# A change to a kernel

A Trainium2 kernel in raw Bass. Each change is traced through the code before it is run; then its result is given, and at the end why.

## The inputs

From the reference program:

~~~python
kernel_name = 'mk_xattn_ffn_d4_seqx_r8_f6e894'
~~~

The reference program's inputs, by name, type and shape:

~~~text
x: float32 [128, 64, 128]
ctx_1024: float32 [128, 64, 128]
mask_SxS2_bk1: bool [64, 64]
L0_xattn_Wq: float32 [128, 128]
L0_xattn_Wk: float32 [128, 128]
L0_xattn_Wv: float32 [128, 128]
L0_xattn_gru_wih: float32 [384, 128]
L0_xattn_gru_whh: float32 [384, 128]
L0_xattn_gru_bih: float32 [384]
L0_xattn_gru_bhh: float32 [384]
L0_xattn_slot_norm_w: float32 [128]
L0_xattn_input_norm_w: float32 [128]
L0_ffn_w_red: float32 [128, 16]
L0_ffn_wg: float32 [8, 16]
L0_ffn_w1: float32 [8, 128, 512]
L0_ffn_b1: float32 [8, 512]
L0_ffn_w2: float32 [8, 512, 128]
L0_ffn_b2: float32 [8, 128]
L1_xattn_Wq: float32 [128, 128]
L1_xattn_Wk: float32 [128, 128]
L1_xattn_Wv: float32 [128, 128]
L1_xattn_Wo: float32 [128, 128]
L1_xattn_q_norm_w: float32 [8]
L1_xattn_k_norm_w: float32 [8]
L1_ffn_gate_W: float32 [128, 4]
L1_ffn_gate_b: float32 [4]
L1_ffn_W1: float32 [4, 128, 128]
L1_ffn_b1: float32 [4, 128]
L1_ffn_g1: float32 [4, 128]
L1_ffn_be1: float32 [4, 128]
L1_ffn_W2: float32 [4, 128, 128]
L1_ffn_b2: float32 [4, 128]
L1_ffn_g2: float32 [4, 128]
L1_ffn_be2: float32 [4, 128]
L2_xattn_W_q: float32 [128, 128]
L2_xattn_b_q: float32 [128]
L2_xattn_W_k: float32 [128, 128]
L2_xattn_b_k: float32 [128]
L2_xattn_W_v: float32 [128, 128]
L2_xattn_b_v: float32 [128]
L2_xattn_W_o: float32 [128, 128]
L2_xattn_b_o: float32 [128]
L2_ffn_router_W: float32 [128, 8]
L2_ffn_router_b: float32 [8]
L2_ffn_W1: float32 [8, 128, 512]
L2_ffn_b1: float32 [8, 512]
L2_ffn_W2: float32 [8, 512, 128]
L2_ffn_b2: float32 [8, 128]
L3_xattn_Wq: float32 [128, 128]
L3_xattn_bq: float32 [128]
L3_xattn_Wk: float32 [128, 128]
L3_xattn_bk: float32 [128]
L3_xattn_Wv: float32 [128, 128]
L3_xattn_bv: float32 [128]
L3_ffn_gate_w: float32 [8, 128]
L3_ffn_gate_b: float32 [8]
L3_ffn_w1: float32 [8, 512, 128]
L3_ffn_b1: float32 [8, 512]
L3_ffn_w2: float32 [8, 128, 512]
L3_ffn_b2: float32 [8, 128]
~~~

## The kernel

This version passes the check below. Parts that the changes do not touch are left out, as marked.

~~~python
from contextlib import ExitStack
import numpy as np
import concourse.bass as bass
from concourse import mybir
F32 = mybir.dt.float32
I32 = mybir.dt.int32
U8 = mybir.dt.uint8
ALU = mybir.AluOpType
ACT = mybir.ActivationFunctionType
AX = mybir.AxisListType
D = 128
TOKENS = 8192
NT = 4
GROUP = NT * D
GROUPS = TOKENS // GROUP
S = 64
# ... lines 17 to 42 left out
def slot_attention(nc, c, x_in, ctx_in, x_out):
# ... lines 44 to 46 left out
    with ExitStack() as ctx:
# ... lines 48 to 63 left out
        h, cT, kT = (m.sb(n, [D, U, GROUP]) for n in ("h", "cT", "kT"))
# ... lines 65 to 75 left out
        bank = m.psum("bank", [D, U, 4, GROUP])
# ... lines 77 to 160 left out
        def _(act):
            act.wait_ge(prep_mm, 1)
            act.wait_ge(weights_in, 16 * LOADS)
            nc.scalar.activation(keyT[:], bank[:, 0, 0, :D], ACT.Copy, scale=w_in[:]).then_inc(prep_set, 1)
            nc.scalar.activation(val3[:], bank[:, 0, 1, :3 * D], ACT.Copy, scale=w_in[:]).then_inc(prep_set, 1)
# ... lines 166 to 173 left out
            def turn(i):
                for u in range(U):
                    act.wait_ge(s["turned_c"], i * U + u + 1)
                    nc.scalar.activation(cT[:, u], bank[:, u, 1], ACT.Copy).then_inc(s["cT_done"], 1)
                for u in range(U):
                    act.wait_ge(s["turned_x"], i * U + u + 1)
                    nc.scalar.activation(h[:, u], bank[:, u, 0], ACT.Copy).then_inc(s["hT_done"], 1)
                for u in range(U):
                    square(i, 0, u)
                for u in range(U):
                    k = i * U + u + 1
                    act.wait_ge(s["keys_mm"], k)
                    nc.scalar.activation(kT[:, u], bank[:, u, 2], ACT.Copy, scale=k_scale[:]).then_inc(s["kT_done"], 1)
                for u in range(U):
                    for t, b in enumerate((3, 2, 3, 2)):
                        act.wait_ge(s["v3_mm"], (i * U + u) * NT + t + 1)
                        nc.scalar.activation(v3[:, u, t], bank[:, u, b, :3 * D], ACT.Copy).then_inc(s["v3_done"], 1)
                for r in range(ROUNDS):
# ... lines 192 to 194 left out
                    for u in range(U):
                        k = (i * ROUNDS + r) * U + u + 1
                        act.wait_ge(s["r_row_mm"], k)
                        nc.scalar.activation(r_row[:, u], bank[:, u, 0, :NT * S], ACT.Copy).then_inc(s["r_row_done"], 1)
                    for u in range(U):
                        act.wait_ge(s["hn_mm"], (i * ROUNDS + r) * U + u + 1)
                        nc.scalar.activation(hn[:, u], bank[:, u, 3], ACT.Identity, scale=0.5, bias=half_b[:, 2:3]).then_inc(s["hn_done"], 1)
# ... lines 202 to 205 left out
                    for u in range(U):
                        k = (i * ROUNDS + r) * U + u + 1
                        act.wait_ge(s["r_mm"], k)
                        nc.scalar.activation(tr[:, u], bank[:, u, 0], ACT.Tanh, scale=0.5, bias=half_b[:, 0:1]).then_inc(s["r_done"], 1)
                        act.wait_ge(s["z_mm"], k)
                        nc.scalar.activation(tz[:, u], bank[:, u, 1], ACT.Tanh, scale=0.5, bias=half_b[:, 1:2]).then_inc(s["tz_done"], 1)
                        act.wait_ge(s["tz_done"], k)
                        nc.scalar.activation(z[:, u], tz[:, u], ACT.Identity, scale=0.5, bias=half[:]).then_inc(s["z_done"], 1)
                        nc.scalar.activation(z_rest[:, u], tz[:, u], ACT.Identity, scale=-0.5, bias=half[:]).then_inc(s["z_rest_done"], 1)
                    for u in range(U):
                        k = (i * ROUNDS + r) * U + u + 1
                        act.wait_ge(s["n_in_done"], k)
                        nc.scalar.activation(n[:, u], n_in[:, u], ACT.Tanh, bias=bih[:, 2:3]).then_inc(s["n_done"], 1)
# ... lines 219 to 313 left out
        def _(pe):
# ... lines 315 to 321 left out
            def open_round(i, r):
                for u in range(U):
# ... lines 324 to 329 left out
                    for t in range(NT):
                        c_ = slice(t * D, (t + 1) * D)
                        last = nc.tensor.matmul(bank[:, u, 1, c_], kT[:, u, c_], h[:, u, c_], start=True, stop=True)
# ... lines 333 to 335 left out
            def turn(i):
# ... lines 337 to 351 left out
                for u in range(U):
                    for t, b in enumerate((3, 2, 3, 2)):
# ... lines 354 to 387 left out
E = 8
# ... lines 389 to 414 left out
def route(nc, c, ph, x_in, gate, xe, prob_out, table_out, weighted):
    with ExitStack() as ctx:
        m = Space(nc, ctx, ph)
        T, N = R_TILES, TOKENS // D
        ident, ones, before = m.sb("ident", [D, D]), m.sb("ones", [D, D]), m.sb("before", [D, D])
# ... lines 420 to 452 left out
        def _(sp):
# ... lines 454 to 459 left out
            bias = c["zero_row"][0:1, :E] if gate == "cosine" else gate[1]
            sp.dma_start(gb[:], bias.broadcast_to([D, E])).then_inc(weights_in, 16)
# ... lines 462 to 505 left out
        def _(act):
# ... lines 507 to 509 left out
            for i in range(R_STEPS):
                for g in range(T // 4):
                    act.wait_ge(s["turned"], i * (T // 4) + g + 1)
                    nc.scalar.activation(xnT[:, i % 2, g * 4 * D:(g + 1) * 4 * D], pT[:, g], ACT.Copy).then_inc(s["xnT_done"], 1)
# ... lines 514 to 518 left out
        def _(dve):
# ... lines 520 to 593 left out
            NS = TOKENS // SLOT
# ... lines 595 to 647 left out
def experts(nc, c, ph, xe, table_in, w, ye, gelu):
# ... lines 649 to 652 left out
    with ExitStack() as ctx:
# ... lines 654 to 696 left out
        def _(act):
            def copy_turned(k, u):
                act.wait_ge(s["turned"], k + 1)
                nc.scalar.activation(xT[:, u], pX[:, u, :SLOT], ACT.Copy).then_inc(s["xT_done"], 1)
            def turn(i, last=False):
                for r in range(RING):
                    k, u = i * RING + r, r % 2
                    act.wait_ge(w1_in[r], 32 * (i + 1))
                    for f in range(F):
# ... lines 706 to 708 left out
                        if gelu:
                            nc.scalar.activation(h[:, u, f], pH[:, u, f], ACT.Gelu, bias=b1[:, r, f:f + 1]).then_inc(s["act_done"], 1)
                        else:
                            nc.scalar.activation(h[:, u, f], pH[:, u, f], ACT.Relu, bias=b1[:, r, f:f + 1]).then_inc(s["act_done"], 1)
# ... lines 713 to 773 left out
HD = D // H
B = GROUP // S
def attention(nc, c, ph, layer, x_in, ctx_in, w, x_out, combined):
    own_keys = layer == 3
    NS = 2 if own_keys else 1
# ... lines 779 to 782 left out
    rope = layer == 1
    project = layer != 3
    TURN = 3 if layer == 2 else 2
    ROPE = TURN + 3
    VALUES = 6 if rope else 5
    with ExitStack() as ctx:
# ... lines 789 to 798 left out
        kT = m.sb("kT", [D, 2, NS, GROUP])
# ... lines 800 to 805 left out
        front = m.psum("front", [D, 2, GROUP])
# ... lines 807 to 813 left out
        if not rope:
            bq, bk, bv = m.sb("bq", [D, 1]), m.sb("bk", [D, 1]), m.sb("bv", [D, D])
            loads += [(bq[:], w["bq"]), (bk[:], w["bk"]), (bv[:], w["bv"].broadcast_to([D, D]))]
# ... lines 817 to 820 left out
        if rope:
# ... lines 822 to 824 left out
            loads += [(tab[:], c["rope"])]
            for k, v in enumerate(w["norm"]):
# ... lines 827 to 837 left out
        s = {k: m.sem(k) for k in (
            "stats_done parts_done mean_done power_done rstd_done norm_done turned_x turned_c xT_done cT_done twice_done "
            "q_mm k_mm q_done k_done own_k_mm own_k_done v_mm v_done masked scores_mm kept negated max_done shifted exp_done "
            "turned_e pt_done pv_mm rden_done normed fin_turned aT_done fin_mm fin_added new_done "
            "q_sq k_sq ssq_done ssqeps_done sqrt_done rr_done qk_scaled swapped cosed roped turned_q turned_k").split()}
# ... lines 843 to 868 left out
                sp.dma_start(c_raw[:], rows(ctx_in, j * GROUP)).then_inc(c_loaded, 16)
            def store(j):
                sp.wait_ge(s["new_done"], j + 1)
                sp.dma_start(rows(x_out, j * GROUP), x_new[:]).then_inc(saved, 16)
            load(0, 0)
            def slot(j, p, b, more):
                if b == 0 and more and combined:
                    sp.wait_ge(y_used, j + 1)
                    load(j + 1, 1 - p)
                if b == 1 and project and not at_start(j):
                    store(j - 1)
                if b == 1 and more and not combined:
                    load(j + 1, 1 - p)
                if b == B - 1 and not project:
                    store(j)
            schedule(sp, slot)
            if project:
                store(LAST)
            sp.wait_ge(saved, 16 * GROUPS)
        @block.gpsimd
        def _(pool):
            nc.gpsimd.memset(minus_half[:], -0.5).then_inc(pool_consts, 1)
            nc.gpsimd.memset(qg[:], 0.0).then_inc(pool_consts, 1)
            nc.gpsimd.memset(vx[:], 0.0).then_inc(pool_consts, 1)
            pool.wait_ge(pool_consts, 3)
            for a in range(2):
                nc.gpsimd.memset(vx[a * S:a * S + S, :, :, :, :, a, HD:].rearrange("p x s b n o -> p (x s b n) o"), 1.0).then_inc(pool_consts, 1)
            pool.wait_ge(weights_in, LOADS)
            pool.wait_ge(pool_consts, 5)
            def rstd_of(j):
                pool.wait_ge(s["power_done"], j + 1)
                nc.gpsimd.tensor_tensor(rstd[:], power[:], minus_half[:], ALU.pow).then_inc(s["rstd_done"], 1)
            def cosines(j):
                if rope:
                    pool.wait_ge(s["swapped"], j + 1)
                    for k in range(2):
                        last = nc.gpsimd.tensor_tensor(qk[:, k], qk[:, k], tab[:, 2 * k].unsqueeze(1).broadcast_to([D, NT * H, HD]), ALU.mult)
                    last.then_inc(s["cosed"], 1)
            def mask(j, p, b):
                n = j * B + b
                pool.wait_ge(s["own_k_done" if own_keys else "k_done"], j + 1)
                if not isinstance(n, int) or n > 1:
                    pool.wait_ge(s["scores_mm"], n - 1)
                for src in range(NS):
                    last = nc.gpsimd.tensor_tensor(kn[:, b % 2, src], kT[:, p, src, b * S:(b + 1) * S].unsqueeze(1).broadcast_to([D, 8, S]),
                                                   n_mask[:].unsqueeze(2).broadcast_to([D, 8, S]), ALU.mult)
                last.then_inc(s["masked"], 1)
            def negate(j, p, b):
                if layer == 2:
                    pool.wait_ge(s["kept"], j * B + b + 1)
                    nc.gpsimd.tensor_tensor(e[:, b % RING, 0], e[:, b % RING, 0], neg[:].unsqueeze(1).broadcast_to([D, 8, S]), ALU.add).then_inc(s["negated"], 1)
            rstd_of(0)
            cosines(0)
            mask(0, 0, 0)
            if layer == 2:
                pool.wait_ge(dve_ready, 1)
            for b in range(LEAD):
                mask(0, 0, b + 1)
                negate(0, 0, b)
            def slot(j, p, b, more):
                if more or b + LEAD + 1 < B:
                    mask(*at(j, p, b + LEAD + 1))
                if more and b == TURN - 1:
                    rstd_of(j + 1)
                if more or b + LEAD < B:
                    negate(*at(j, p, b + LEAD))
                if more and b == 4:
                    cosines(j + 1)
            schedule(pool, slot)
        @block.scalar
        def _(act):
            act.wait_ge(weights_in, LOADS)
            act.wait_ge(dve_consts, 1)
            def turned(j):
                act.wait_ge(s["turned_x"], j + 1)
                nc.scalar.activation(xT[:], front[:, 0], ACT.Copy).then_inc(s["xT_done"], 1)
                act.wait_ge(s["turned_c"], j + 1)
                nc.scalar.activation(cT[:], front[:, 1], ACT.Copy).then_inc(s["cT_done"], 1)
            def double(j):
                for n, one in enumerate((cT, xT)[:NS]):
# ... lines 949 to 955 stand in the diff
                    src = front[f, 0].rearrange("p (b q) -> p b q", b=B)
                    if rope:
                        last = nc.scalar.activation(qg[f, p, :, g], src, ACT.Copy)
# ... lines 959 to 969 stand in the diff
            def squares(j):
                act.wait_ge(s["q_mm"], j + 1)
                nc.scalar.activation(qs[:, 0].rearrange("p n d -> p (n d)"), front[:, 0], ACT.Square).then_inc(s["q_sq"], 1)
                act.wait_ge(s["k_mm"], j + 1)
                nc.scalar.activation(qs[:, 1].rearrange("p n d -> p (n d)"), front[:, 1], ACT.Square).then_inc(s["k_sq"], 1)
            def roots(j):
                act.wait_ge(s["ssqeps_done"], j + 1)
                nc.scalar.activation(rr[:], ssq[:], ACT.Sqrt).then_inc(s["sqrt_done"], 1)
            def exps(j, p, b):
                act.wait_ge(s["shifted"], j * B + b + 1)
                nc.scalar.activation(e[:, b % RING], e[:, b % RING], ACT.Exp).then_inc(s["exp_done"], 1)
            def finish(j):
                act.wait_ge(s["fin_turned"], j + 1)
                nc.scalar.activation(aT[:], front[:, 0], ACT.Copy).then_inc(s["aT_done"], 1)
            turned(0)
            if rope:
                squares(0)
                double(0)
                roots(0)
                keys_queries(0, 0)
            else:
                keys_queries(0, 0)
                double(0)
            for b in range(AHEAD):
                exps(0, 0, b)
            def slot(j, p, b, more):
                n = j * B + b
                for src in range(NS):
                    act.wait_ge(s["turned_e"], n * NS + src + 1)
                    nc.scalar.activation(pt[:, b % 2, src].rearrange("p m q -> p (m q)"), turn[:, src], ACT.Copy).then_inc(s["pt_done"], 1)
                if more and b == TURN:
                    turned(j + 1)
                if more and rope and b == TURN + 1:
                    roots(j + 1)
                if more or b + AHEAD < B:
                    exps(*at(j, p, b + AHEAD))
                if more and b == TURN:
                    if rope:
                        squares(j + 1)
                    else:
                        keys_queries(j + 1, 1 - p)
                    double(j + 1)
                if more and rope and b == ROPE:
                    keys_queries(j + 1, 1 - p)
                if b == 0 and project and not at_start(j):
                    finish(j - 1)
            schedule(act, slot)
            if project:
                finish(LAST)
        @block.vector
        def _(dve):
            dve.wait_ge(weights_in, LOADS)
            if rope:
                nc.vector.tensor_tensor(tab[:], tab[:], wrow[:], ALU.mult).then_inc(dve_consts, 1)
            elif layer == 2:
                nc.vector.tensor_scalar(bq[:], bq[:], SCALE, None, ALU.mult).then_inc(dve_consts, 1)
                dve.wait_ge(dve_consts, 1)
                nc.vector.tensor_scalar(keep[:], m8[:].bitcast(U8), -1.0, 1.0, ALU.mult, ALU.add)
                nc.vector.tensor_scalar(neg[:], m8[:].bitcast(U8), -1e9, None, ALU.mult).then_inc(dve_ready, 1)
                dve.wait_ge(dve_ready, 1)
            else:
                nc.vector.tensor_scalar(bq[:], bq[:], SCALE, None, ALU.mult).then_inc(dve_consts, 1)
            dve.wait_ge(dve_consts, 1)
            dve.wait_ge(pool_consts, 5)
            def mean_variance(j, p):
                dve.wait_ge(x_loaded[p], 16 * ((j - p) // 2 + 1) if isinstance(j, int) else 8 * (j - p) + 16)
                if combined:
                    dve.wait_ge(y_in, 16 * (j + 1))
                    if not isinstance(j, int) or j > 1:
                        dve.wait_ge(s["new_done"], j - 1)
                    for t in range(NT):
                        last = nc.vector.scalar_tensor_tensor(x_res[:, p, t], y[:, t], prob[:, bass.ds(j * NT + t, 1)], x_raw[:, t], ALU.mult, ALU.add)
                    last.then_inc(y_used, 1)
                    dve.wait_ge(y_used, j + 1)
                moments(nc, dve, x_res[:, p], NT, stats, parts, mean[:], power[:], s, j + 1)
            def norm(j, p):
                dve.wait_ge(s["rstd_done"], j + 1)
                for t in range(NT):
                    last = nc.vector.tensor_scalar(xn[:, t], x_res[:, p, t], mean[:, t:t + 1], rstd[:, t:t + 1], ALU.subtract, ALU.mult)
                last.then_inc(s["norm_done"], 1)
            def values(j, p, steps):
                for n in steps:
                    src, half = V_STEPS[n]
                    bank = front[:, n % 2].rearrange("p (b n a d) -> p b n a d", b=4, a=2, d=HD)
                    dve.wait_ge(s["v_mm"], j * len(V_STEPS) + n + 1)
                    for a in range(2):
                        f = slice(a * S, a * S + S)
                        for_heads = vx[f, p, src, half * 4:half * 4 + 4, :, a, :HD]
                        if rope:
                            last = nc.vector.tensor_copy(for_heads, bank[f, :, :, a])
                        else:
                            bias = bv[f].rearrange("p (n a d) -> p n a d", a=2, d=HD)[:, :, a].unsqueeze(1).broadcast_to([S, 4, 8, HD])
                            last = nc.vector.tensor_tensor(for_heads, bank[f, :, :, a], bias, ALU.add)
# ... lines 1063 to 1069 left out
            def scale(j):
# ... lines 1071 to 1073 left out
                for k in range(2):
                    last = nc.vector.tensor_tensor(qk[:, k], front[:, k].rearrange("p (n d) -> p n d", d=HD),
# ... lines 1076 to 1088 left out
            def before_softmax(j, p, b):
                if rope and b == 1:
                    mean_variance(j, p)
            def after_row(j, p, b):
                if not rope and b == TURN - 2:
# ... lines 1094 to 1096 left out
                if rope and b == TURN:
                    rms(j)
                if rope and b == TURN + 1:
                    scale(j)
                if rope and b == TURN + 2:
# ... lines 1102 to 1131 left out
            def finish(j, p):
                dve.wait_ge(s["fin_mm"], j + 1)
                if not isinstance(j, int) or j:
                    dve.wait_ge(saved, 16 * j)
                res = x_res[:, p].rearrange("p t f -> p (t f)")
                new = x_new[:].rearrange("p t f -> p (t f)")
                if layer == 2:
                    nc.vector.tensor_tensor(new, front[:, 1], res, ALU.add).then_inc(s["fin_added"], 1)
                    dve.wait_ge(s["fin_added"], j + 1)
                    nc.vector.tensor_tensor(x_new[:], x_new[:], bo[:].unsqueeze(1).broadcast_to([D, NT, D]), ALU.add).then_inc(s["new_done"], 1)
                else:
                    nc.vector.tensor_tensor(new, front[:, 1], res, ALU.add).then_inc(s["new_done"], 1)
            for b in range(B):
                before_softmax(0, 0, b)
                after_row(0, 0, b)
            if layer == 2:
                for b in range(LEAD):
                    keep_scores(0, 0, b)
            for b in range(AHEAD):
                softmax(0, 0, b)
            def slot(j, p, b, more):
                n = j * B + b
                if b == 1 and project and not at_start(j):
                    finish(j - 1, 1 - p)
                if more:
                    before_softmax(j + 1, 1 - p, b)
                if layer == 2 and (more or b + LEAD < B):
                    keep_scores(*at(j, p, b + LEAD))
                if more or b + AHEAD < B:
                    softmax(*at(j, p, b + AHEAD))
                dve.wait_ge(s["pv_mm"], n + 1)
                sums = pv[:, b % 2, :2 * 8 * (HD + 1)].rearrange("p (n d) -> p n d", d=HD + 1)
                nc.vector.reciprocal(rden[:, b % 2], sums[:, :, HD]).then_inc(s["rden_done"], 1)
                dve.wait_ge(s["rden_done"], n + 1)
                out = slice((b % 2) * S, (b % 2) * S + S)
                for g in range(2):
                    f = slice(g * S, g * S + S)
                    last = nc.vector.tensor_tensor(attn[out, p, b // 2, g * S:(g + 1) * S].rearrange("p (n d) -> p n d", d=HD),
                                                   sums[f, g * 8:(g + 1) * 8, :HD], rden[f, b % 2, g * 8:(g + 1) * 8].unsqueeze(2).broadcast_to([S, 8, HD]), ALU.mult)
                last.then_inc(s["normed"], 1)
                if more:
                    after_row(j + 1, 1 - p, b)
                if b == B - 1 and not project:
                    if not at_start(j):
                        dve.wait_ge(saved, 16 * j)
                    dve.wait_ge(s["normed"], (j + 1) * B)
                    nc.vector.tensor_tensor(x_new[:], attn[:, p], x_res[:, p], ALU.add).then_inc(s["new_done"], 1)
            schedule(dve, slot)
            if project:
                finish(LAST, 1)
        @block.tensor
        def _(pe):
            pe.wait_ge(weights_in, LOADS)
            pe.wait_ge(pool_consts, 5)
            def turn_inputs(j):
                pe.wait_ge(s["norm_done"], j + 1)
                if not at_start(j):
                    pe.wait_ge(s["v_done"], j * len(V_STEPS))
                if project and (not isinstance(j, int) or j > 1):
                    pe.wait_ge(s["new_done"], j - 1)
                for t in range(NT):
                    last = nc.tensor.transpose(front[:, 0, t * D:(t + 1) * D], xn[:, t], ident[:])
                last.then_inc(s["turned_x"], 1)
                pe.wait_ge(c_loaded, 16 * (j + 1))
                for t in range(NT):
                    last = nc.tensor.transpose(front[:, 1, t * D:(t + 1) * D], c_raw[:, t], ident[:])
                last.then_inc(s["turned_c"], 1)
            def keys_queries(j):
                if rope:
                    for (mm, done), a, wt, k in ((("q_mm", "xT_done"), xT, wq, 0), (("k_mm", "cT_done"), cT, wk, 1)):
                        pe.wait_ge(s[done], j + 1)
                        for t in range(NT):
                            last = nc.tensor.matmul(front[:, k, t * D:(t + 1) * D], a[:, t * D:(t + 1) * D], wt[:], start=True, stop=True)
                        last.then_inc(s[mm], 1)
                else:
                    pe.wait_ge(s["xT_done"], j + 1)
                    nc.tensor.matmul(front[:, 0], wq[:], xT[:], start=True, stop=True).then_inc(s["q_mm"], 1)
                    pe.wait_ge(s["cT_done"], j + 1)
                    nc.tensor.matmul(front[:, 1], wk[:], cT[:], start=True, stop=True).then_inc(s["k_mm"], 1)
            def own_keys_mm(j):
                pe.wait_ge(s["q_done"], j + 1)
# ... lines 1213 to 1219 stand in the diff
            def values(j, steps):
                for n in steps:
# ... lines 1222 to 1227 stand in the diff
                    for b in range(4):
                        feats = twice[src][:, half * 4 + b].rearrange("p a k -> p (a k)")
                        last = nc.tensor.matmul(front[:, n % 2, b * D:(b + 1) * D], feats, wv[:], start=True, stop=True)
                    last.then_inc(s["v_mm"], 1)
            def scores(j, p, b):
                n = j * B + b
                pe.wait_ge(s["q_done"], j + 1)
                pe.wait_ge(s["masked"], n + 1)
                if not isinstance(n, int) or n >= AHEAD:
                    pe.wait_ge(s["kept" if layer == 2 else "shifted"], n - AHEAD + 1)
                for src in range(NS):
                    last = nc.tensor.matmul(sc[:, b % AHEAD, src], qg[:, p, b].rearrange("p g q -> p (g q)"),
                                            kn[:, b % 2, src].rearrange("p n k -> p (n k)"), start=True, stop=True)
                last.then_inc(s["scores_mm"], 1)
            turn_inputs(0)
            keys_queries(0)
            if own_keys:
                own_keys_mm(0)
            if rope:
                turn_roped(0)
            values(0, range(0, NS))
            values(0, range(NS, 2 * NS))
            for b in range(LEAD):
                scores(0, 0, b)
            def turn_attn(j, p):
                pe.wait_ge(s["normed"], (j + 1) * B)
                for t in range(NT):
                    last = nc.tensor.transpose(front[:, 0, t * D:(t + 1) * D], attn[:, p, t], ident[:])
                last.then_inc(s["fin_turned"], 1)
            def finish(j):
                pe.wait_ge(s["aT_done"], j + 1)
                for t in range(NT):
                    last = nc.tensor.matmul(front[:, 1, t * D:(t + 1) * D], aT[:, t * D:(t + 1) * D], wo[:], start=True, stop=True)
                last.then_inc(s["fin_mm"], 1)
            def slot(j, p, b, more):
                n = j * B + b
                pe.wait_ge(s["exp_done"], n + 1)
                for src in range(NS):
                    if not at_start(n):
                        pe.wait_ge(s["pt_done"], n * NS)
                    for k in range(4):
                        last = nc.tensor.transpose(turn[:, src, k * D:(k + 1) * D], e[:, b % RING, src, 2 * k:2 * k + 2].rearrange("p n k -> p (n k)"), ident[:])
                    last.then_inc(s["turned_e"], 1)
                if not own_keys and (more or b + LEAD < B):
                    scores(*at(j, p, b + LEAD))
                if more and b == TURN:
                    turn_inputs(j + 1)
                if b == 0:
# ... lines 1276 to 1281 stand in the diff
                for src in range(NS):
                    pe.wait_ge(s["pt_done"], n * NS + src + 1)
                    for k in range(4):
                        values_of = vx[:, p, src, b].rearrange("p (g m) a d -> p g m (a d)", g=2)[:, :, k]
                        last = nc.tensor.matmul(out[:, :, k], pt[:, b % 2, src, k], values_of, start=(src == 0 and k == 0), stop=(src == NS - 1), skip_group_check=True)
                last.then_inc(s["pv_mm"], 1)
                if more and b == TURN:
                    keys_queries(j + 1)
                if own_keys and (more or b + LEAD < B):
# ... lines 1291 to 1298 stand in the diff
                    finish(j - 1)
            schedule(pe, slot)
            if project:
                turn_attn(LAST, 1)
                finish(LAST)
E4 = 4
def layernorm_experts(nc, c, ph, x_in, w, x_out):
    U = 2
    with ExitStack() as ctx:
        m = Space(nc, ctx, ph)
        ident, ones = m.sb("ident", [D, D]), m.sb("ones", [D, D])
        gw, gb, falling = m.sb("gw", [D, E4]), m.sb("gb", [D, E4]), m.sb("falling", [D, E4])
        w1, w2 = m.sb("w1", [D, E4, D]), m.sb("w2", [D, E4, D])
        b1, g1, be1 = (m.sb(n, [D, E4]) for n in ("b1", "g1", "be1"))
        b2, g2, be2 = m.sb("b2", [D, E4, D]), m.sb("g2", [D, E4, D]), m.sb("be2", [E4, D])
        wmean = m.sb("wmean", [D, 4, E4])
        minus_half, euler = m.sb("minus_half", [D, NT]), m.sb("euler", [D, NT])
        x, xn, xT = m.sb("x", [D, U, NT, D]), m.sb("xn", [D, U, NT, D]), m.sb("xT", [D, U, GROUP])
        stats, parts = m.sb("stats", [D, U, NT, 6]), m.sb("parts", [D, U, 3, NT])
        mean, power, rstd = (m.sb(n, [D, U, NT]) for n in ("mean", "power", "rstd"))
        score, eq, hot1, hot2, left = (m.sb(n, [D, U, NT, E4]) for n in ("score", "eq", "hot1", "hot2", "left"))
        share = m.sb("share", [D, 2, U, NT, E4])
        top1, top2, pick, ratio, w_first, w_second = (m.sb(n, [D, U, NT]) for n in ("top1", "top2", "pick", "ratio", "w_first", "w_second"))
        hb, sq, hid = (m.sb(n, [D, U, E4, GROUP]) for n in ("hb", "sq", "hid"))
        root, inv, diag = m.sb("root", [D, U, E4, NT]), m.sb("inv", [D, U, E4, NT]), m.sb("diag", [D, U, E4, NT, D])
        y, ysq = m.sb("y", [D, U, NT, E4, D]), m.sb("ysq", [D, U, E4 * D])
        ssq = m.sb("ssq", [D, U, NT, E4])
        shareT = m.sb("shareT", [E4, U, GROUP])
        mixed, x_new = (m.sb(n, [D, U, NT, D]) for n in ("mixed", "x_new"))
        x_sum = m.sb("x_sum", [D, 2, U, NT, D])
        ln_eps = m.sb("ln_eps", [D, 1])
        bank = m.psum("bank", [D, U, 4, GROUP])
        loads = [(ident[:], c["ident"]), (ones[:], c["ones"]), (gw[:], w["gate_W"]), (gb[:], w["gate_b"].broadcast_to([D, E4])),
                 (falling[:], c["falling"][:, :E4]), (b1[:], w["b1T"]), (g1[:], w["g1T"]), (be1[:], w["be1T"]), (be2[:], w["be2"]),
                 (w1[:], w["W1"].rearrange("(e p) f -> p e f", e=E4)), (w2[:], w["W2"].rearrange("(e p) f -> p e f", e=E4)),
                 (b2[:].rearrange("p e f -> p (e f)"), w["b2"].broadcast_to([D, E4 * D])),
                 (g2[:].rearrange("p e f -> p (e f)"), w["g2"].broadcast_to([D, E4 * D]))]
        LOADS = 16 * len(loads)
        weights_in, pool_consts, mean_steps, b1_mm = (m.sem(n) for n in ("weights_in", "pool_consts", "mean_steps", "b1_mm"))
        x_loaded = [m.sem(f"x_loaded{u}") for u in range(U)]
        saved = [m.sem(f"saved{u}") for u in range(U)]
        s = {k: m.sem(k) for k in (
            "stats_done parts_done mean_done power_done rstd_done norm_done turned xT_done logits_mm score_done top1_done eq1_done "
            "eqw1_done pick1_done hot1_done left_done top2_done eq2_done eqw2_done pick2_done hot2_done diff_done ratio_done "
            "den_done first_done second_done share1_done share_done hid_mm sq_done var_mm root_done inv_done diag_done row_mm scaled_done hid_done "
            "y_mm y_done ysq_done ssq_done var2_done std2_done inv2_done factor_done weighed gained mixed_done share_turned "
            "shareT_done offset_mm sum_done sum2_done new_done").split()}
        block = ctx.enter_context(nc.Block())
        STEPS = GROUPS // U
        VAR = 64
        def nth(i, a, u):
            return i * (E4 * U) + a * U + u + 1
        def schedule(eng, hidden, gate, tail):
            def turn(i, last=False):
                for q in range(2):
                    step = i * 2 + q
                    more = not (last and q)
                    hidden(step, q, more)
                    if more:
                        gate(step + 1, 1 - q)
                    tail(step, q, more)
            turns(eng, STEPS // 2, turn, True)
        @block.sync
        def _(sp):
            for u in range(U):
                sp.dma_start(x[:, u], rows(x_in, u * GROUP)).then_inc(x_loaded[u], 16)
            for dst, src in loads:
                sp.dma_start(dst, src).then_inc(weights_in, 16)
            def load(i):
                for u in range(U):
                    sp.wait_ge(s["sum_done"], (i - 1) * U + u + 1)
                    sp.dma_start(x[:, u], rows(x_in, i * U * GROUP + u * GROUP)).then_inc(x_loaded[u], 16)
            def store(i):
                for u in range(U):
                    sp.wait_ge(s["new_done"], i * U + u + 1)
                    sp.dma_start(rows(x_out, i * U * GROUP + u * GROUP), x_new[:, u]).then_inc(saved[u], 16)
            def hidden(i, q, more):
                if not at_start(i):
                    store(i - 1)
            def gate(i, q):
# ... lines 1379 to 1425 left out
        def _(act):
            act.wait_ge(mean_steps, 4)
            def gate(i, q):
                for u in range(U):
                    act.wait_ge(s["turned"], i * U + u + 1)
                    nc.scalar.activation(xT[:, u], bank[:, u, 0], ACT.Copy).then_inc(s["xT_done"], 1)
            def weigh(i, n):
                u, t = n // NT, n % NT
                act.wait_ge(s["factor_done"], i * U + u + 1)
                for e in range(E4):
                    last = nc.scalar.activation(y[:, u, t, e], y[:, u, t, e], ACT.Copy, scale=ssq[:, u, t, e:e + 1])
                last.then_inc(s["weighed"], 1)
            def hidden(i, q, more):
                for e in range(E4):
                    for u in range(U):
                        act.wait_ge(s["hid_mm"], nth(i, e, u))
                        nc.scalar.activation(hb[:, u, e], bank[:, u, 2 + e % 2], ACT.Identity, bias=b1[:, e:e + 1])
                        nc.scalar.activation(sq[:, u, e], bank[:, u, 2 + e % 2], ACT.Square, bias=b1[:, e:e + 1]).then_inc(s["sq_done"], 1)
                        if not at_start(i):
                            weigh(i - 1, e * U + u)
                for u in range(U):
                    act.wait_ge(s["var_mm"], nth(i, E4 - 1, u))
                    nc.scalar.activation(root[:, u].rearrange("p e t -> p (e t)"), bank[:, u, 1, VAR:VAR + E4 * NT], ACT.Sqrt, scale=1.0 / D, bias=ln_eps[:]).then_inc(s["root_done"], 1)
                for e in range(E4):
                    for u in range(U):
                        act.wait_ge(s["scaled_done"], nth(i, e, u))
                        nc.scalar.activation(hid[:, u, e], sq[:, u, e], ACT.Relu, scale=g1[:, e:e + 1], bias=be1[:, e:e + 1]).then_inc(s["hid_done"], 1)
            def tail(i, q, more):
# ... lines 1454 to 1459 left out
                for u in range(U):
                    act.wait_ge(s["share_turned"], i * U + u + 1)
                    nc.scalar.activation(shareT[:, u], bank[:E4, u, 1], ACT.Copy).then_inc(s["shareT_done"], 1)
# ... lines 1463 to 1470 left out
        def _(dve):
# ... lines 1472 to 1495 left out
            def gate(i, q):
                for u in range(U):
# ... lines 1498 to 1503 left out
                    for n, (src, top, hot) in enumerate(((score, top1, hot1), (left, top2, hot2)), 1):
# ... lines 1505 to 1714 left out
def rope_tables():
    out = np.zeros((D, 4, HD), np.float32)
    for k, (theta, scale) in enumerate(((32.0, HD ** -0.5), (1000.0, 1.0))):
# ... lines 1718 to 1723 left out
def constants():
    ar = np.arange
    return {
# ... lines 1727 to 1737 left out
        "rope": rope_tables(),
# ... lines 1739 to 1784 left out
~~~

## The check

Each version is built for the chip and then run in the instruction-level simulator with its race detector on. The run must end, and the outputs must be finite and agree with the reference within bounds. A version can fail by a data race, a semaphore race, a deadlock, NaN or inf, wrong values, a read of memory that it has not written, or a refusal by the build. The simulator fills memory that was never written with NaN and refuses most reads of bytes that still belong to an earlier tile.

## Change 1, to the kernel above

~~~diff
--- before.py
+++ after.py
@@ -949,7 +949,13 @@
                     act.wait_ge(s[("cT_done", "xT_done")[n]], j + 1)
                     last = nc.scalar.activation(twice[n][:], one[:].rearrange("p (b k) -> p b k", b=B).unsqueeze(2).broadcast_to([D, B, 2, S]), ACT.Copy)
                 last.then_inc(s["twice_done"], 1)
-            def keys_queries(j, p):
+            def keys(j, p):
+                act.wait_ge(s["turned_k" if rope else "k_mm"], j + 1)
+                if rope:
+                    nc.scalar.activation(kT[:, p, 0], front[:, 1], ACT.Copy).then_inc(s["k_done"], 1)
+                else:
+                    nc.scalar.activation(kT[:, p, 0], front[:, 1], ACT.Identity, bias=bk[:]).then_inc(s["k_done"], 1)
+            def queries(j, p):
                 act.wait_ge(s["turned_q" if rope else "q_mm"], j + 1)
                 for g in range(2):
                     f = slice(g * S, g * S + S)
@@ -959,11 +965,12 @@
                     else:
                         last = nc.scalar.activation(qg[f, p, :, g], src, ACT.Identity, scale=SCALE, bias=bq[f])
                 last.then_inc(s["q_done"], 1)
-                act.wait_ge(s["turned_k" if rope else "k_mm"], j + 1)
+            def keys_queries(j, p):
                 if rope:
-                    nc.scalar.activation(kT[:, p, 0], front[:, 1], ACT.Copy).then_inc(s["k_done"], 1)
-                else:
-                    nc.scalar.activation(kT[:, p, 0], front[:, 1], ACT.Identity, bias=bk[:]).then_inc(s["k_done"], 1)
+                    keys(j, p)
+                queries(j, p)
+                if not rope:
+                    keys(j, p)
                 if own_keys:
                     act.wait_ge(s["own_k_mm"], j + 1)
                     nc.scalar.activation(kT[:, p, 1], front[:, 0], ACT.Identity, bias=bk[:]).then_inc(s["own_k_done"], 1)
@@ -1213,7 +1220,7 @@
                 nc.tensor.matmul(front[:, 0], wk[:], xT[:], start=True, stop=True).then_inc(s["own_k_mm"], 1)
             def turn_roped(j):
                 pe.wait_ge(s["roped"], j + 1)
-                for k, name in enumerate(("turned_q", "turned_k")):
+                for k, name in ((1, "turned_k"), (0, "turned_q")):
                     for t in range(NT):
                         last = nc.tensor.transpose(front[:, k, t * D:(t + 1) * D], qk[:, k, t * H:(t + 1) * H].rearrange("p n d -> p (n d)"), ident[:])
                     last.then_inc(s[name], 1)
@@ -1222,6 +1229,7 @@
                     src, half = V_STEPS[n]
                     if n < 2:
                         pe.wait_ge(s["twice_done"], j + 1)
+                        pe.wait_ge(s["q_done"], j + 1)
                         pe.wait_ge(s["own_k_done" if own_keys and n == 0 else "k_done"], j + 1)
                     else:
                         pe.wait_ge(s["v_done"], j * len(V_STEPS) + n - 1)
@@ -1276,6 +1284,8 @@
                     pe.wait_ge(s["v_done"], (j + 1) * len(V_STEPS))
                     if project and not at_start(j):
                         turn_attn(j - 1, 1 - p)
+                if more and rope and b == ROPE:
+                    turn_roped(j + 1)
                 if not isinstance(n, int) or n > 1:
                     pe.wait_ge(s["normed"], n - 1)
                 out = pv[:, b % 2, :144].rearrange("p (g m x) -> p g m x", g=2, m=4)
@@ -1291,8 +1301,6 @@
                     scores(*at(j, p, b + LEAD))
                 if more and own_keys and b == TURN:
                     own_keys_mm(j + 1)
-                if more and rope and b == ROPE:
-                    turn_roped(j + 1)
                 if more and b in (VALUES, VALUES + 1):
                     values(j + 1, range((b - VALUES) * NS, (b - VALUES + 1) * NS))
                 if b == 0 and project and not at_start(j):
~~~

### Trace

1. The diff, hunk by hunk.
 - Hunks 1 and 2 (ACT): `keys_queries` is split into `keys` (reads `front[:, 1]`, writes `kT[:, p, 0]`, increments `k_done`) and `queries` (reads `front[:, 0]`, writes `qg`, increments `q_done`). With `rope` the keys go first; otherwise the queries do.
 - Hunk 3 (PE): `turn_roped` fills bank 1 (`turned_k`) before bank 0 (`turned_q`).
 - Hunk 4 (PE): `values` gains a `q_done` wait for n < 2.
 - Hunks 5 and 6 (PE): in slot b == ROPE, `turn_roped(j + 1)` moves from behind the pv matmuls to in front of them.

2. ACT without rope. `queries` waits `q_mm`, then `keys` waits `k_mm`, then the `own_k_mm` part follows. Operands, order and increments equal the old text. `src`, `f` and `last` stay inside `queries`; `keys` uses only `j`, `p` and outer names. These layers are unchanged on ACT.

3. ACT with rope. Do the two sides meet in opposite orders? PE increments `turned_k` after four transposes into bank 1, then `turned_q` after four into bank 0. ACT waits `turned_k`, copies bank 1, then waits `turned_q`. Both go k, then q, so neither holds the other. While ACT reads bank 1, PE may write bank 0. `front` is `[D, 2, GROUP]` fp32, 2048 bytes per plane, thus two PSUM banks; the Trainium skill (PSUM) confines collisions to one bank and quadrant.

4. Who now protects bank 0? Formerly `k_done` came after the queries on ACT's queue, so it covered both reads. Now `k_done` = j+1 may arrive while bank 0 is still to be read, and `values` n = 0 writes `front[:, 0]`. The new line `pe.wait_ge(s["q_done"], j + 1)` covers it, and its increment sits on the second `qg` activation. For n = 1, bank 1 has `k_done`. The hazard is closed.

5. Does the added wait stall another layer? For j = 0, ACT's `keys_queries(0, 0)` waits for nothing behind PE's `values(0, ...)`, and its producers `q_mm`, or `turned_q`, are issued earlier on PE. With `own_keys`, `own_keys_mm` already waits `q_done`. In the steady rope loop ACT supplies `q_done` in slot 5 and PE asks in slot 6 (`VALUES = 6`). It can be met.

6. Other readers of `kT` and `qg`. Pool `mask` waits `k_done`; `scores` waits `q_done` and `masked`. Each still waits for its own writer. Slot j writes half 1-p, whose users belong to group j-1; the exps of j that ACT has passed follow those scores. The overwrite is ordered.

7. The moved block: TURN = 2, ROPE = 5. PE slot 5 is now: `exp_done`, transposes of e, scores, `turn_roped(j + 1)` waiting `roped` ≥ j+2, then `pt_done`, pv. Can `roped` depend on pv of slot 5? DVE waits `pv_mm` n+1 before `after_row` of each slot. Printed rope stages are `rms` at b = 2, `scale` at 3, and a body at `TURN + 2` = 4. A stage at 4 needs pv of slot 4, already issued. A stage producing `roped` in `after_row` at 5 would form a cycle. The body at 4 and what follows it are left out, so no line shows such a later stage.

8. Pool's part: `cosines(j + 1)` at b == 4 follows a mask whose `scores_mm` bound is 4+LEAD within the group, so scores up to index 3+LEAD, issued by PE slot 3. It then waits `swapped`, ahead of `cosed`. Nothing printed there needs pv of slot 5.

9. ACT in slot 5 copies `turned_e` to `pt` before its exps and `keys_queries`, so `pt_done` for PE's pv is not behind `turned_k`. ACT's `exps(b + AHEAD)` needs DVE softmax, which stands before DVE's pv wait. No loop here.

10. Does the earlier `turn_roped` overwrite `front` too soon? Its wait for `roped` follows `scale`, which reads both banks, and `squares` feeds the sums that `scale` needs. The pv output is another buffer. The last group has `more` false, so nothing is turned; j = 0 uses the prologue.

11. The riskiest access is `values` writing bank 0, closed by the new `q_done` wait. The one residual risk is a deadlock if `roped` were produced in DVE slot 5; the printed stage at 4 points the other way. The forecast is a pass.

Verdict before the run: it passes the check (chance of passing: 77 in 100).

### Result

The version passed the check.

## Why change 1 passed

A near version failed with a data race:

~~~text
PsumBankConflict: PSUM bank conflict (core 0): Activation READ(att1_front) and the earlier PE WRITE(att1_front) both use PSUM bank 0, partitions 0-31, and nothing orders them: the earlier instruction is PE instruction #2200 and engine Activation is only synchronized with PE instructions through #2196.
Prior Instruction I-5924 :  PE Matmult out=[dt.float32@att1_front_set+384:[[1024, 128], [1, 128]]] in=[dt.float32@att1_wv_set:[[128, 128], [1, 128]], dt.float32@att1_twice0_set+384:[[1024, 128], [1, 128]]] start_tensor_calc=True stop_tensor_calc=True tile_size=(128, 128) tile_position=(0, 0)  update:S[att1_v_mm]++1
[cut]
~~~

From that version to this one:

~~~diff
--- before.py
+++ after.py
@@ -1230,4 +1230,5 @@
                     if n < 2:
                         pe.wait_ge(s["twice_done"], j + 1)
+                        pe.wait_ge(s["q_done"], j + 1)
                         pe.wait_ge(s["own_k_done" if own_keys and n == 0 else "k_done"], j + 1)
                     else:
~~~

With `rope`, ACT now copies the keys out of `front[:, 1]` before the queries out of `front[:, 0]`. Previously `k_done` came behind the query activations on ACT's queue, so the wait on `k_done` in PE's `values` covered both banks. After the reorder `k_done` says nothing about the query reads, while `values` with n = 0 writes `front[:, 0]`.

The added `pe.wait_ge(s["q_done"], j + 1)` restores that order, because `q_done` is incremented by the last `qg` activation.

The near version lacks only that line. Its message names an Activation read of `att1_front` against a PE write to PSUM bank 0 that nothing orders. The PE instruction is a matmul on `att1_twice0_set` and `att1_wv_set` that updates `att1_v_mm`: the last matmul of a `values` step. Layer 1 is the `rope` layer. The Activation instruction is not printed; it is likely one of the two `qg` copies.

Moving `turn_roped(j + 1)` ahead of the pv matmuls did not deadlock in the run. The rule that one bank and quadrant may not be used by two engines at once is in the Trainium skill's PSUM page, and the message enforces it.

On a chip. No chip run of this version is shown, and a pass in the simulator leaves that open.

The trace in hindsight. The forecast was right. Step 4 decided it: it found that `k_done` no longer covers the bank 0 reads and named the `q_done` line, which is the near version's fault exactly. Step 3's split into two banks holds: 512 fp32 are 2048 bytes. Step 7 rested on left-out DVE lines and left a deadlock open; the run settles that no such cycle occurs. Step 8's bound recounts: the mask for index 5+LEAD needs `scores_mm` of 4+LEAD, thus scores up to index 3+LEAD, issued in PE slot 3. Step 10 also leans on the left-out middle of `scale` and `rms`.

To carry over. When two reads on one engine are reordered, check every wait on the semaphore that used to come last: it no longer covers the read now behind it, and a writer of that PSUM bank needs a wait that covers that read, here the one on the other semaphore.
